# A change to a kernel

A Trainium2 kernel in Tile for eight cores. Each change is traced through the code before it is run; then its result is given, and at the end why.

## The inputs

From the reference program:

~~~python
kernel_name = 'mk_macaron_d1_jaxref_r4_dad05e'
~~~

The reference program's inputs, by name, type and shape, before any split over the cores:

~~~text
L0_attn_x: bfloat16 [8, 512, 512]
L0_attn_qkv_w: bfloat16 [1536, 512]
L0_attn_qkv_norm_w: bfloat16 [512]
L0_attn_proj_w: bfloat16 [512, 512]
L0_attn_proj_norm_w: bfloat16 [512]
L0_attn_norm_w: bfloat16 [512]
L0_attn_s: bfloat16 [16]
L0_ffn_W1: bfloat16 [2048, 512]
L0_ffn_W2: bfloat16 [512, 2048]
L0_ffn_W3: bfloat16 [2048, 512]
~~~

## The kernel

This version passes the check below.

~~~python
import math
import numpy as np
import ml_dtypes
from concourse import mybir, bass
from concourse.libnrt import PhysicalAddress, get_dma_mask_from_physical, logical_to_physical_core_id
BF = mybir.dt.bfloat16
F32 = mybir.dt.float32
AF = mybir.ActivationFunctionType
ALU = mybir.AluOpType
ET = mybir.EngineType
AX = mybir.AxisListType
GROUPS = [list(range(8))]
EPS_F32 = float(np.finfo(np.float32).eps)
def input_shard_spec():
    eight = ("core_a", "core_b", "hbm")
    return {
        "L0_attn_x": (eight, None, None),
        "L0_ffn_W2": (eight, None),
    }
def _consts():
    i = np.arange(128)
    c = np.zeros((128, 648), np.float32)
    pc = np.array([[bin(a & b).count("1") for b in i] for a in i])
    c[:, 0:128] = 1.0 - 2.0 * (pc % 2)
    c[:, 128:256] = np.maximum(i[None, :] - i[:, None], 0)
    c[:, 256:384] = np.where(i[None, :] >= i[:, None], 0.0, 1e30)
    c[:, 384:512] = (i[None, :] // 32) == (i[:, None] // 32)
    c[:, 512:640] = i[None, :]
    c[:, 640:644] = (i[:, None] // 32) == np.arange(4)[None, :]
    c[:, 644] = 128 - i
    c[0:64, 645] = 1.0
    c[64:128, 646] = 1.0
    return c.astype(ml_dtypes.bfloat16)
def kernel(tc, ins, outs):
    nc = tc.nc
    x_d = ins["L0_attn_x"]
    w1_d, w2_d, w3_d = ins["L0_ffn_W1"], ins["L0_ffn_W2"], ins["L0_ffn_W3"]
    qkv_d, proj_d = ins["L0_attn_qkv_w"], ins["L0_attn_proj_w"]
    out = outs[0]
    V, S, G, T = nc.vector, nc.scalar, nc.gpsimd, nc.tensor
    with tc.sbuf_pool(name="one", bufs=1) as one, tc.sbuf_pool(name="wk", bufs=2) as wk, \
            tc.sbuf_pool(name="sm", bufs=4) as sm, tc.psum_pool(name="ps", bufs=1) as ps, \
            tc.manual_schedule(engines={ET.PE, ET.Activation, ET.DVE, ET.Pool}):
        def pA(name="pa"):
            return ps.tile([128, 512], F32, name=name, tag="a", bufs=4)
        def pM(name="pm"):
            return ps.tile([128, 512], F32, name=name, tag="m", bufs=2)
        def pT(name="pt"):
            return ps.tile([128, 4, 128], BF, name=name, tag="t", bufs=2)
        xt = one.tile([128, 4, 512], BF, name="xt")
        wlT = one.tile([128, 2, 2, 4, 128], BF, name="wlT")
        ident_t = one.tile([128, 128], BF, name="ident")
        cst = one.tile([128, 648], BF, name="cst")
        s_bc = one.tile([128, 16], BF, name="s_bc")
        rA = one.tile([128, 4, 2, 8, 64], BF, name="rA")
        rB = one.tile([128, 8, 2, 4, 128], BF, name="rB")
        rC = one.tile([128, 4, 2, 8, 32], BF, name="rC")
        rW2 = one.tile([128, 8, 16, 64], BF, name="rW2")
        rQ = one.tile([128, 8, 4, 256], BF, name="rQ")
        rS = one.tile([128, 8, 2], F32, name="rS")
        rQf = rQ[:].rearrange("p r a b -> p (r a b)")
        pieces = [(0, 0, 512), (1, 0, 512), (2, 0, 512), (3, 0, 256), (3, 256, 256)]
        rO = [rQf[:, i * 3584:(i + 1) * 3584].rearrange("p (r d) -> p r d", r=7) for i in range(2)]
        rO += [one.tile([128, 7, w], BF, name=f"rO{a}_{b}")[:] for a, b, w in pieces[2:]]
        x1 = [one.tile([128, 512], F32, name=f"x1_{t}") for t in range(4)]
        x3 = [one.tile([128, 512], BF, name=f"x3_{t}") for t in range(4)]
        xnT = [one.tile([128, 4, 512], BF, name=f"xnT{i}") for i in range(2)]
        xnT.append(xnT[0])
        hid = one.tile([128, 16, 512], BF, name="hid")
        maskT = one.tile([128, 16, 128], BF, name="maskT")
        lamq = one.tile([128, 4, 128], BF, name="lamq")
        lam2 = one.tile([128, 20], F32, name="lam2")
        strhs = one.tile([128, 4, 2], BF, name="strhs")
        mhalf = one.tile([128, 2], F32, name="mhalf")
        st_cm = tc.sbuf_pool(name="st", bufs=1)
        stp = st_cm.__enter__()
        wl = stp.tile([128, 2, 2, 512], BF, name="wl")
        shA = stp.tile([128, 512], BF, name="shA")
        shB = stp.tile([128, 2, 512], BF, name="shB")
        shC = stp.tile([128, 512], BF, name="shC")
        shQ = stp.tile([128, 2, 512], BF, name="shQ")
        wv = stp.tile([128, 128], BF, name="wv")
        ident = ident_t[:]
        hmat = cst[:, 0:128]
        diff = cst[:, 128:256]
        cmask = cst[:, 256:384]
        bm4 = cst[:, 384:512].unsqueeze(1).to_broadcast([128, 4, 128])
        ramp = cst[:, 512:640]
        sel = cst[:, 640:644]
        xv = x_d[0].rearrange("(t p) d -> p t d", p=128)
        idr = nc.inline_tensor(np.eye(128).astype(ml_dtypes.bfloat16), name="ident_table")
        cdr = nc.inline_tensor(_consts(), name="cst_table")
        def rows(w, a, b):
            return w[a:b, :].rearrange("(t p) d -> p t d", p=128)
        S.preload_act_table(AF.Silu)
        nc.sync.dma_start(out=xt[:, 0, :], in_=xv[:, 0, :])
        nc.scalar.dma_start(out=ident_t[:], in_=idr[:, :])
        nc.sync.dma_start(out=xt[:, 1, :], in_=xv[:, 1, :])
        for q, i in ((nc.scalar, 0), (nc.sync, 1)):
            q.dma_start(out=wl[:, i:i + 1, 0, :], in_=rows(w1_d, i * 128, i * 128 + 128))
            q.dma_start(out=wl[:, i:i + 1, 1, :], in_=rows(w3_d, i * 128, i * 128 + 128))
        nc.scalar.dma_start(out=xt[:, 2:4, :], in_=xv[:, 2:4, :])
        pid = nc.sync.partition_id()
        for i, w in enumerate((w1_d, w3_d)):
            nc.sync.dma_start(out=shA[64 * i:64 * i + 64, :], in_=w[bass.ds(pid * 64 + 256, 64), :])
        for i, w in enumerate((w1_d, w3_d)):
            nc.sync.dma_start(out=shB[:, i, :], in_=w[bass.ds(pid * 128 + 768, 128), :])
        for i, w in enumerate((w1_d, w3_d)):
            nc.sync.dma_start(out=shC[32 * i:32 * i + 32, :], in_=w[bass.ds(pid * 32 + 1792, 32), :])
        def evac(eng, o, i):
            if eng is S:
                S.activation(o, i, AF.Copy)
            else:
                eng.tensor_copy(o, i)
        def stats(src, mv):
            st = sm.tile([128, 6], F32, name="st")
            V.bn_stats(st[:], src)
            V.bn_aggr(mv, st[:])
        def rpow(o, i):
            G.tensor_tensor(o, i, mhalf[:, 0:i.shape[1]], op=ALU.pow)
        def normalize(src, mean, r):
            xn = wk.tile([128, 512], BF, name="xn", bufs=3)
            V.tensor_scalar(xn[:], src, mean, r, op0=ALU.subtract, op1=ALU.mult)
            return xn
        early = [(("t", 2), ("m", 2), ("a", 4), ("a", 4)), 0]
        def transp4(src):
            tag, bufs = early[0][early[1] % len(early[0])]
            early[1] += 1
            p = ps.tile([128, 4, 128], BF, name="pnt", tag=tag, bufs=bufs)
            for dt in range(4):
                n = src.shape[0]
                T.transpose(p[:, dt, 0:n], src[:, dt * 128:(dt + 1) * 128], ident[0:n, 0:n])
            return p
        def w13(ht, m, dt):
            if ht < 2:
                return wlT[:, ht, m, dt, :]
            if ht < 6:
                return rA[:, dt, m, 2 * (ht - 2):2 * (ht - 2) + 2, :].rearrange("p r c -> p (r c)")
            if ht < 14:
                return rB[:, ht - 6, m, dt, :]
            return rC[:, dt, m, 4 * (ht - 14):4 * (ht - 14) + 4, :].rearrange("p r c -> p (r c)")
        def act_mul(o, pl, pg):
            sg = wk.tile([128, 512], BF, name="sg", bufs=3)
            S.activation(sg[:], pg[:], AF.Silu)
            v = (lambda a: a.rearrange("p (k n) -> p k n", k=o.shape[1])) if len(o.shape) == 3 else (lambda a: a)
            V.tensor_tensor(o, v(pl[:]), v(sg[:]), op=ALU.mult)
        def up_part(pp, k, c, c0=0):
            for m in (0, 1):
                for dt in range(4):
                    T.matmul(pp[m][:, k * 256 + c * 128:k * 256 + c * 128 + 128], w13(k, m, dt),
                             xnT[0][:, dt, c0 + c * 128:c0 + c * 128 + 128], start=(dt == 0), stop=(dt == 3))
        def up_quad(xT, t, q):
            cs = slice(t * 128, (t + 1) * 128)
            pg, pl = pA("pg"), pA("pl")
            for m, p in ((0, pg), (1, pl)):
                for k in range(4):
                    for dt in range(4):
                        T.matmul(p[:, k * 128:(k + 1) * 128], w13(4 * q + k, m, dt), xT[:, dt, cs],
                                 start=(dt == 0), stop=(dt == 3))
            act_mul(hid[:, 4 * q:4 * q + 4, cs], pl, pg)
        def up_full(xT, ht):
            pg, pl = pA("pg"), pA("pl")
            for m, p in ((0, pg), (1, pl)):
                for dt in range(4):
                    T.matmul(p[:], w13(ht, m, dt), xT[:, dt, :], start=(dt == 0), stop=(dt == 3))
            act_mul(hid[:, ht, :], pl, pg)
        def down(t, a=0, w=512, p=None, hs=range(16)):
            p = p or pM("pd")
            for h in hs:
                T.matmul(p[:, 0:w], hid[:, h, t * 128:(t + 1) * 128], rW2[:, a // 64:(a + w) // 64, h, :],
                         start=(h == 0), stop=(h == 15))
            return p
        def local_tile(ht, m, eng):
            p = transp4(wl[:, ht, m, :])
            evac(eng, wlT[:, ht, m, :, :], p[:])
        with tc.collective(replica_groups=GROUPS, shared_outs=[rA[:], rB[:], rC[:]], sems=3) as cc:
            sA, sB, sC = cc.sems
            def bcast(dst, src, sem, buf, pat="R p f -> S p R f", cc=cc):
                cc.remote_dma_broadcast_einops(dst, src, remote_sem=sem, repeat=pat)
                cc.wait_inc(sem, 16, acquire=[buf])
            G.memset(mhalf[:], -0.5)
            G.memset(shC[64:128, :], 0.0)
            G.memset(wv[:], 0.0)
            onef = stp.tile([128, 128], F32, name="onef")
            G.memset(onef[:], 1.0)
            warm = one.tile([128, 128], BF, name="warm")
            V.memset(warm[:], 0.0)
            pw = pM("pwarm")
            for _ in range(30):
                T.matmul(pw[:, 0:128], warm[:], warm[:], start=True, stop=True)
            mv = one.tile([128, 4, 2], F32, name="mv")
            v2 = one.tile([128, 4], F32, name="v2")
            rr0 = one.tile([128, 4], F32, name="rr0")
            def bn(i):
                st = sm.tile([128, 6], F32, name="st")
                V.bn_stats(st[:], xt[:, i, :])
                return st
            def ln_stats(i, st=None):
                V.bn_aggr(mv[:, i, :], (st or bn(i))[:])
                V.tensor_scalar(v2[:, i:i + 1], mv[:, i, 1:2], 1e-5, None, op0=ALU.add)
                rpow(rr0[:, i:i + 1], v2[:, i:i + 1])
            def ln_norm(i):
                return normalize(xt[:, i, :], mv[:, i, 0:1], rr0[:, i:i + 1])
            def xfin(i, xn, eng):
                p = transp4(xn[:])
                evac(eng, xnT[0][:, :, i * 128:(i + 1) * 128], p[:])
            ln_stats(0)
            local_tile(0, 0, S)
            pw10 = transp4(wl[:, 1, 0, :])
            local_tile(0, 1, S)
            ln_stats(1)
            xn0 = ln_norm(0)
            evac(V, wlT[:, 1, 0, :, :], pw10[:])
            xn1 = ln_norm(1)
            xfin(0, xn0, V)
            st2 = bn(2)
            pw11 = transp4(wl[:, 1, 1, :])
            xfin(1, xn1, S)
            ln_stats(2, st2)
            early[0] = early[0][0:2]
            h0, h1 = (pA("pg0"), pA("pl0")), (pA("pg1"), pA("pl1"))
            up_part(h0, 0, 0)
            wa = stp.tile([128, 4, 128], BF, name="wa")
            p = transp4(shA[:])
            evac(S, wlT[:, 1, 1, :, :], pw11[:])
            evac(S, wa[:], p[:])
            bcast(rA[:].rearrange("p a m r c -> p (a m) r c"), wa[:].rearrange("p a (m c) -> p (a m) c", c=64),
                  sA, rA[:], "R p a c -> S p a R c")
            ln_stats(3)
            for b in (shQ, cst):
                G.memset(b[0:1, 0:1] if b is not shQ else b[0:1, 0, 0:1], 0.0)
            nc.sync.dma_start(out=shQ[:, 0, :], in_=qkv_d[bass.ds(pid * 128, 128), :])
            nc.sync.dma_start(out=shQ[0:64, 1, :], in_=qkv_d[bass.ds(pid * 64 + 1024, 64), :])
            nc.sync.dma_start(out=shQ[64:128, 1, :], in_=proj_d[bass.ds(pid * 64, 64), :])
            nc.sync.dma_start(out=cst[:], in_=cdr[:, :])
            nc.sync.dma_start(out=s_bc[:], in_=ins["L0_attn_s"][None, :].to_broadcast([128, 16]))
            for i, k in enumerate(("L0_attn_qkv_norm_w", "L0_attn_norm_w", "L0_attn_proj_norm_w")):
                nc.sync.dma_start(out=wv[4 * i:4 * i + 4, :], in_=ins[k].rearrange("(g p) -> g p", p=128))
            up_part(h0, 0, 1)
            wb = stp.tile([128, 2, 4, 128], BF, name="wb")
            for m in range(2):
                p = transp4(shB[:, m, :])
                evac(S, wb[:, m, :, :], p[:])
                if m == 0:
                    up_part(h0, 1, 0)
            bcast(rB[:].rearrange("p r a b c -> p r (a b c)"), wb[:].rearrange("p a b c -> p (a b c)"), sB, rB[:])
            xn2 = ln_norm(2)
            xn3 = ln_norm(3)
            xfin(2, xn2, V)
            up_part(h0, 1, 1)
            xfin(3, xn3, V)
            wc = stp.tile([128, 4, 64], BF, name="wc")
            pc = transp4(shC[:])
            act_mul(hid[:, 0:2, 0:256], h0[1], h0[0])
            evac(S, wc[:], pc[:, :, 0:64])
            bcast(rC[:].rearrange("p a m r c -> p (a m) r c"), wc[:].rearrange("p a (m c) -> p (a m) c", c=32),
                  sC, rC[:], "R p a c -> S p a R c")
            for c in range(2):
                for k in range(2):
                    up_part(h1, k, c, 256)
            act_mul(hid[:, 0:2, 256:512], h1[1], h1[0])
            early[0] = early[0][0:1]
            up_full(xnT[0], 2)
            up_full(xnT[0], 3)
            ab = one.tile([128, 2], F32, name="ab")
            sums = one.tile([128, 2], F32, name="sums")
            gs = one.tile([128, 2], F32, name="gs")
            gq = one.tile([128, 2], F32, name="gq")
            th = one.tile([128, 2, 2], F32, name="th")
            w2t = stp.tile([128, 1024], BF, name="w2t")
            hA = stp.tile([128, 1024], F32, name="hA")
            hB = stp.tile([128, 1024], F32, name="hB")
            w2p = stp.tile([128, 1024], BF, name="w2p")
            wqT = stp.tile([128, 4, 256], BF, name="wqT")
            wq3 = stp.tile([128, 4, 256], BF, name="wq3")
            wcol = one.tile([128, 12], F32, name="wcol")
            wf = one.tile([128, 2, 4], F32, name="wf")
            arg = stp.tile([128, 20, 128], F32, name="arg")
            arg2 = stp.tile([128, 20], F32, name="arg2")
            spx = stp.tile([128, 4, 4], F32, name="spx")
            sp = stp.tile([128, 4], F32, name="sp")
            lnb = one.tile([128, 1], F32, name="lnb")
            G.memset(lnb[:], -0.5 * math.log(32.0))
            def bg_sums():
                for i in range(2):
                    jk = wk.tile([128, 512], BF, name="jk", bufs=1)
                    S.activation(jk[:], shQ[:, i, :], AF.Abs, accum_out=ab[:, i:i + 1])
                V.scalar_tensor_tensor(sums[:, 0:1], ab[:, 1:2], cst[:, 645:646], ab[:, 0:1], op0=ALU.mult, op1=ALU.add)
                V.tensor_tensor(sums[:, 1:2], ab[:, 1:2], cst[:, 646:647], op=ALU.mult)
            def bg_w2b():
                for q in range(2):
                    p = pM("ph")
                    T.matmul(p[:], hmat, w2t[:, q * 512:(q + 1) * 512], start=True, stop=True)
                    S.activation(hA[:, q * 512:(q + 1) * 512], p[:], AF.Copy, scale=0.5 / math.sqrt(2048.0))
            def bg_w2c(lv):
                src, dst = ((hA, hB), (hB, hA), (hA, hB), (hB, w2p))[lv]
                y = 64 << lv
                sv = src[:].rearrange("p (x two y) -> p x two y", two=2, y=y)
                dv = dst[:].rearrange("p (x two y) -> p x two y", two=2, y=y)
                V.tensor_tensor(dv[:, :, 0, :], sv[:, :, 0, :], sv[:, :, 1, :], op=ALU.add)
                V.tensor_tensor(dv[:, :, 1, :], sv[:, :, 0, :], sv[:, :, 1, :], op=ALU.subtract)
                if lv == 3:
                    bcast(rW2[:].rearrange("p r a b -> p r (a b)"), w2p[:], s2, rW2[:], cc=c2)
            def bg_wcol():
                pw = pT("pwv")
                T.transpose(pw[:, 0, :], wv[:], ident)
                V.tensor_copy(wcol[:], pw[:, 0, 0:12])
                V.memset(strhs[:], 1.0)
                V.tensor_tensor(strhs[:, :, 1], wcol[:, 4:8], wcol[:, 4:8], op=ALU.mult)
            def bg_gs():
                V.tensor_reduce(gs[:], rS[:].rearrange("p r k -> p k r"), axis=AX.X, op=ALU.add)
            def bg_g():
                p = pM("pgs")
                T.matmul(p[:, 0:2], onef[:], gs[:], start=True, stop=True)
                V.tensor_scalar(gq[:, 0:1], p[:, 0:1], 1.0 / (1536 * 512), 1e-5, op0=ALU.mult, op1=ALU.max)
                V.tensor_scalar(gq[:, 1:2], p[:, 1:2], 1.0 / (512 * 512), 1e-5, op0=ALU.mult, op1=ALU.max)
                V.tensor_scalar(th[:, 0, :], gq[:], 0.5, None, op0=ALU.mult)
                V.tensor_scalar(th[:, 1, :], gq[:], -0.5, None, op0=ALU.mult)
                V.tensor_scalar(wf[:, 0, :], wcol[:, 0:4], gq[:, 0:1], None, op0=ALU.mult)
                V.scalar_tensor_tensor(wf[:, 1, :], wcol[:, 4:8], gq[:, 1:2], wcol[:, 8:12], op0=ALU.mult, op1=ALU.mult)
            def bg_tern(k):
                c0, c1 = ((0, 192), (192, 256))[k]
                lt = stp.tile([128, 4, 192], BF, name=f"lt{k}")
                lv = lt[:, :, 0:c1 - c0]
                V.tensor_scalar(lv, wqT[:, :, c0:c1], th[:, 1, k:k + 1], None, op0=ALU.is_lt)
                V.scalar_tensor_tensor(lv, wqT[:, :, c0:c1], th[:, 0, k:k + 1], lv, op0=ALU.is_gt, op1=ALU.subtract)
                V.tensor_tensor(wq3[:, :, c0:c1], lv, wf[:, k, :].unsqueeze(2).to_broadcast([128, 4, c1 - c0]), op=ALU.mult)
                if k == 1:
                    bcast(rQ[:].rearrange("p r a b -> p r (a b)"), wq3[:].rearrange("p a b -> p (a b)"), sQ, rQ[:], cc=c2)
            def bg_tab0():
                V.tensor_tensor(spx[:], s_bc[:].rearrange("p (g j) -> p g j", j=4),
                                sel.unsqueeze(1).to_broadcast([128, 4, 4]), op=ALU.mult)
                V.tensor_reduce(sp[:], spx[:], axis=AX.X, op=ALU.add)
                V.tensor_tensor(arg2[:, 0:16], s_bc[:], cst[:, 644:645].to_broadcast([128, 16]), op=ALU.mult)
                V.tensor_scalar(arg2[:, 16:20], sp[:], 128.0, None, op0=ALU.mult)
            def bg_tab1(g):
                G.tensor_tensor(arg[:, 4 * g:4 * g + 4, :], diff.unsqueeze(1).to_broadcast([128, 4, 128]),
                                s_bc[:, 4 * g:4 * g + 4].unsqueeze(2).to_broadcast([128, 4, 128]), op=ALU.mult)
            def bg_causal(g):
                G.tensor_tensor(arg[:, 4 * g:4 * g + 4, :], arg[:, 4 * g:4 * g + 4, :],
                                cmask.unsqueeze(1).to_broadcast([128, 4, 128]), op=ALU.add)
            def bg_tab3():
                G.tensor_tensor(arg[:, 16:20, :], ramp.unsqueeze(1).to_broadcast([128, 4, 128]),
                                sp[:].unsqueeze(2).to_broadcast([128, 4, 128]), op=ALU.mult)
            def tab_exp():
                S.activation(lam2[:], arg2[:], AF.Exp, scale=-1.0)
                S.activation(lamq[:], arg[:, 16:20, :], AF.Exp, bias=lnb[:], scale=-1.0)
                S.activation(maskT[:], arg[:, 0:16, :], AF.Exp, bias=lnb[:], scale=-1.0)
                S.preload_act_table(AF.Silu)
            def bg_zero():
                for r in rO[2:]:
                    G.memset(r, 0.0)
            bg = {
                4: [bg_wcol], 5: [bg_sums, bg_zero],
                7: [bg_w2b, lambda: bg_w2c(0)], 8: [lambda: bg_w2c(1)], 9: [bg_gs, lambda: bg_w2c(2)],
                10: [lambda: bg_w2c(3), bg_g, lambda: bg_tern(0)],
                11: [lambda: bg_tern(1), bg_tab0, lambda: bg_tab1(0)],
                12: [lambda: bg_tab1(1), lambda: bg_causal(0)], 13: [lambda: bg_tab1(2), lambda: bg_causal(1)],
                14: [lambda: bg_tab1(3), lambda: bg_causal(2)], 15: [lambda: bg_causal(3), bg_tab3],
            }
            def ups(a, b):
                for ht in range(a, b):
                    up_full(xnT[0], ht)
                    for f in bg.get(ht, ()):
                        f()
            hold = one.tile([1, 2], BF, name="hold")
        nc.sync.dma_start_transpose(out=w2t[:].rearrange("p (a d) -> p a d", d=64), in_=w2_d[:, :])
        for i in range(2):
            nc.sync.dma_start_transpose(out=wqT[:, :, i * 128:(i + 1) * 128], in_=shQ[:, i, :])
        ups(4, 8)
        G.tensor_copy(hold[:, 0:1], hid[0:1, 6, 511:512])
        with tc.collective(replica_groups=GROUPS, shared_outs=[rW2[:], rQ[:], rS[:]], sems=3) as c2:
            s2, sQ, sS = c2.sems
            bcast(rS[:], sums[:], sS, rS[:], cc=c2)
            ups(8, 16)
        def chain(p, t, res, rr=None):
            if rr is None:
                V.tensor_tensor(x1[t][:], p[:], res, op=ALU.add)
            else:
                V.scalar_tensor_tensor(x1[t][:], p[:], rr, res, op0=ALU.mult, op1=ALU.add)
            mvt = sm.tile([128, 2], F32, name="mvt")
            vt = sm.tile([128, 1], F32, name="vt")
            rt = sm.tile([128, 1], F32, name="rt")
            stats(x1[t][:], mvt[:])
            if rr is None:
                V.tensor_scalar(vt[:], mvt[:, 1:2], 1.0 + EPS_F32, EPS_F32 * 1e-5, op0=ALU.mult, op1=ALU.add)
            else:
                V.tensor_scalar(vt[:], mvt[:, 1:2], 1e-5, None, op0=ALU.add)
            rpow(rt[:], vt[:])
            mr_[t] = (mvt, rt)
        def norm(t):
            mvt, rt = mr_[t]
            xn_[t] = normalize(x1[t][:], mvt[:, 0:1], rt[:])
        def fin(dst, t):
            nc.sync.dma_start_transpose(out=dst[:, :, t * 128:(t + 1) * 128], in_=xn_[t][:])
        xn_, mr_ = {}, {}
        p = down(0)
        chain(p, 0, xt[:, 0, :])
        tab_exp()
        norm(0)
        st_cm.__exit__(None, None, None)
        at_cm = tc.sbuf_pool(name="at", bufs=1, reuse_waits="tile")
        atp = at_cm.__enter__()
        qT = atp.tile([128, 4, 512], BF, name="qT")
        kT = atp.tile([128, 4, 4, 128], BF, name="kT")
        ql = atp.tile([128, 4, 512], BF, name="ql")
        vs = [atp.tile([128, 512], BF, name=f"vs{c}") for c in range(4)]
        vl = [atp.tile([128, 16, 32], BF, name=f"vl{c}") for c in range(3)]
        kn = [atp.tile([128, 4, 128], BF, name=f"kn{c}") for c in range(3)]
        oT = [atp.tile([128, 4, 128], BF, name=f"oT{c}") for c in range(4)]
        Sb = [atp.tile([128, 4, 128], BF, name=f"Sb{c}") for c in range(3)]
        Sd = [atp.tile([128, 4, 128], BF, name=f"Sd{c}") for c in range(2)]
        sTs = {}
        pss = {}
        pos = {}
        osqs = {}
        rrs = {}
        def CS(c):
            return slice(c * 128, (c + 1) * 128)
        def qk(t, parts=(1, 0)):
            for part in parts:
                dstT = (qT[:, :, CS(t)], kT[:, t, :, :])[part]
                p = pM("pqk")
                for i in range(4):
                    for ct in range(4):
                        T.matmul(p[:, i * 128:(i + 1) * 128], rQ[:, part * 4 + i, ct, 0:128], xnT[1][:, ct, CS(t)],
                                 start=(ct == 0), stop=(ct == 3))
                evac(S, dstT, p[:].rearrange("p (k n) -> p k n", k=4))
        def qlam(c):
            V.tensor_tensor(ql[:, :, CS(c)], qT[:, :, CS(c)], lamq[:], op=ALU.mult)
        def vproj(c):
            p = pM("pv")
            for ct in range(4):
                T.matmul(p[:], xnT[1][:, ct, CS(c)], rQ[:, :, ct, 128:192], start=(ct == 0), stop=(ct == 3))
            evac(S, vs[c][:], p[:])
            if c < 3:
                G.tensor_tensor(vl[c][:], vs[c][:].rearrange("p (h e) -> p h e", e=32),
                                lam2[:, 0:16].unsqueeze(2).to_broadcast([128, 16, 32]), op=ALU.mult)
        def ktr(c):
            nc.sync.dma_start_transpose(out=kn[c][:], in_=kT[:, c, :, :].rearrange("p g n -> p (g n)"))
        def score(c, first=2):
            sT = wk.tile([128, 4, 4, 128], BF, name="sT")
            sTs[c] = sT
            pp = [pA("psc") for _ in range(4)]
            for g in range(4):
                for j in range(4):
                    T.matmul(pp[j][:, g * 128:(g + 1) * 128], kT[32 * j:32 * j + 32, c, g, :],
                             qT[32 * j:32 * j + 32, g, CS(c)], start=True, stop=True)
            pss[c] = pp
            for j in range(first):
                score1(c, j)
        def score1(c, j):
            V.tensor_tensor(sTs[c][:, j, :, :], pss[c][j][:].rearrange("p (g t) -> p g t", g=4), maskT[:, j::4, :],
                            op=ALU.mult)
        def score2(c, j):
            raw = wk.tile([128, 4, 128], BF, name="raw", bufs=3)
            evac(S, raw[:], pss[c][j][:].rearrange("p (g t) -> p g t", g=4))
            (G if j == 3 else V).tensor_tensor(sTs[c][:, j, :, :], raw[:], maskT[:, j::4, :], op=ALU.mult)
        def omat(c):
            po = pM("po")
            if c > 0:
                for g in range(4):
                    T.matmul(po[:, g * 128:(g + 1) * 128], Sb[c - 1][:, g, :], ql[:, g, CS(c)], start=(g == 0), stop=False,
                             skip_group_check=True)
            for g in range(4):
                for j in range(4):
                    T.matmul(po[32 * j:32 * j + 32, g * 128:(g + 1) * 128], vs[c][:, (g * 4 + j) * 32:(g * 4 + j + 1) * 32],
                             sTs[c][:, j, g, :], start=(c == 0), stop=True, skip_group_check=True)
            po4 = po[:].rearrange("p (g t) -> p g t", g=4)
            osq = wk.tile([128, 4, 128], BF, name="osq")
            osqs[c] = osq
            S.activation(osq[:], po4, AF.Square)
            evac(S, oT[c][:], po4)
        def kvmat(c):
            pkv = ps.tile([128, 512], F32, name="pkv", tag="t", bufs=2)
            vlv = vl[c][:].rearrange("p h e -> p (h e)")
            for g in range(4):
                T.matmul(pkv[:, g * 128:(g + 1) * 128], kn[c][:, g, :], vlv[:, g * 128:(g + 1) * 128], start=True, stop=True)
            pkv4 = pkv[:].rearrange("p (g t) -> p g t", g=4)
            if c == 0:
                V.tensor_tensor(Sb[c][:], pkv4, bm4, op=ALU.mult)
            else:
                V.tensor_tensor(Sb[c][:], pkv4, bm4, op=ALU.mult)
                V.tensor_tensor(Sb[c][:], Sb[c][:], Sd[c - 1][:], op=ALU.add)
            if c < 2:
                G.tensor_tensor(Sd[c][:], Sb[c][:], lam2[:, 16:20].unsqueeze(2).to_broadcast([128, 4, 128]), op=ALU.mult)
        def ostat(c):
            pst = ps.tile([128, 2], F32, name="pst", tag="t", bufs=2)
            for g in range(4):
                T.matmul(pst[:], osqs[c][:, g, :], strhs[:, g, :], start=(g == 0), stop=(g == 3))
            u = sm.tile([128, 1], F32, name="u")
            rr = sm.tile([128, 1], F32, name="rr")
            V.tensor_scalar(u[:], pst[:, 0:1], EPS_F32 / 512, EPS_F32 * 1e-6, op0=ALU.mult, op1=ALU.add)
            V.scalar_tensor_tensor(u[:], pst[:, 1:2], 1.0 / 512, u[:], op0=ALU.mult, op1=ALU.add)
            rpow(rr[:], u[:])
            rrs[c] = rr
        def oproj(c):
            pp = pM("pp")
            for g in range(4):
                T.matmul(pp[:], oT[c][:, g, :], rQ[:, :, g, 192:256], start=(g == 0), stop=(g == 3))
            chain(pp, c, x1[c][:], rrs[c][:])
        x2T = xnT[2]
        p = down(1)
        chain(p, 1, xt[:, 1, :])
        fin(xnT[1], 0)
        norm(1)
        p = down(2)
        chain(p, 2, xt[:, 2, :])
        fin(xnT[1], 1)
        qk(0)
        vproj(0)
        norm(2)
        ktr(0)
        score(0)
        score2(0, 3)
        score2(0, 2)
        p = down(3)
        chain(p, 3, xt[:, 3, :])
        fin(xnT[1], 2)
        qk(1)
        vproj(1)
        norm(3)
        qlam(1)
        ktr(1)
        kvmat(0)
        fin(xnT[1], 3)
        omat(0)
        score(1)
        qk(2, (1,))
        ostat(0)
        score2(1, 3)
        qk(2, (0,))
        score2(1, 2)
        vproj(2)
        qlam(2)
        ktr(2)
        kvmat(1)
        omat(1)
        score(2, 1)
        score2(2, 3)
        oproj(0)
        score2(2, 2)
        score2(2, 1)
        ostat(1)
        qk(3, (1,))
        norm(0)
        qk(3, (0,))
        qlam(3)
        omat(2)
        score(3)
        fin(x2T, 0)
        score2(3, 3)
        oproj(1)
        kvmat(2)
        vproj(3)
        ostat(2)
        norm(1)
        score2(3, 2)
        up_quad(x2T, 0, 0)
        oproj(2)
        up_quad(x2T, 0, 1)
        fin(x2T, 1)
        norm(2)
        omat(3)
        up_quad(x2T, 0, 2)
        ostat(3)
        up_quad(x2T, 0, 3)
        oproj(3)
        fin(x2T, 2)
        up_quad(x2T, 1, 0)
        norm(3)
        up_quad(x2T, 1, 1)
        fin(x2T, 3)
        for q in range(2, 4):
            up_quad(x2T, 1, q)
        G.tensor_copy(hold[:, 1:2], hid[0:1, 15, 255:256])
        first = down(0)
        with tc.collective(replica_groups=GROUPS, shared_outs=rO, sems=9) as co:
            groups = (((1, 8, 1),),) * 3 + (((1, 4, 1), (4, 8, 1)), ((1, 3, 1), (4, 7, 1), (3, 8, 4)))
            base = (0, 1, 2, 3, 5)
            def send(n, a, w, last):
                t, a0, w0 = pieces[n]
                src = x3[t][:, a:a + w]
                ov = out.rearrange("r (t p) d -> t p r d", p=128)[t]
                for arm in tc.SwitchCoreId([ET.Pool, ET.SP], n=128):
                    r, first = arm.logical % 8, arm.logical - arm.logical % 8
                    phys = [logical_to_physical_core_id(first + i, 0, trn_type="TRN2") for i in range(8)]
                    pa = PhysicalAddress.from_phys(phys[0])
                    masks = [get_dma_mask_from_physical(q, phys[0]) for q in phys]
                    if r > 0:
                        k = [r in range(*g) for g in groups[n]].index(True)
                        co.remote_dma(rO[n][:, r - 1, a - a0:a - a0 + w], src, remote_sem=co.sems[base[n] + k],
                                      pid=pa.pnc, routing_id=pa.rid, dma_engine_mask=masks[r], local_sem=co.sems[-1])
                        if n == len(pieces) - 1 and last:
                            co.wait_inc(co.sems[-1], masks[r].bit_count() * sends, acquire_for_writing=[b[:] for b in x3])
                    elif last:
                        if n == 0:
                            co.wait_entry_barrier(synchronizes=[rO[0]])
                        bits = [m.bit_count() * w0 // w for m in masks]
                        nc.sync.dma_start(out=ov[:, 0, a0:a0 + w0], in_=x3[t][:, a0:a0 + w0])
                        for k, (lo, hi, st) in enumerate(groups[n]):
                            co.wait_inc(co.sems[base[n] + k], sum(bits[lo:hi:st]), acquire=[rO[n][:, lo - 1:hi - 1:st, :]])
                            nc.sync.dma_start(out=ov[:, lo:hi:st, a0:a0 + w0], in_=rO[n][:, lo - 1:hi - 1:st, :])
            sends = len(pieces) + 2
            def fdown(t, p0=None):
                todo = [(n, a) for n, (tt, a0, w0) in enumerate(pieces) if tt == t
                        for a in range(a0, a0 + w0, 128 if t == 3 else w0)]
                w = 128 if t == 3 else pieces[todo[0][0]][2]
                ahead = {}
                if t == 3:
                    for (n, a), k in zip(todo, (12, 4)):
                        ahead[a] = down(t, a, w, hs=range(k)), k
                for n, a in todo:
                    p = down(t, a, w, ahead[a][0], range(ahead[a][1], 16)) if a in ahead else p0 or down(t, a, w)
                    V.tensor_tensor(x3[t][:, a:a + w], p[:, 0:w], x1[t][:, a:a + w], op=ALU.add)
                    send(n, a, w, a + w == sum(pieces[n][1:]))
            fdown(0, first)
            for q in range(4):
                up_quad(x2T, 2, q)
            fdown(1)
            up_quad(x2T, 3, 0)
            fdown(2)
            for q in range(1, 4):
                up_quad(x2T, 3, q)
            fdown(3)
        at_cm.__exit__(None, None, None)
~~~

## The check

Each version is built for the chip and then run in the instruction-level simulator with its race detector on. The run must end, and the outputs must be finite and agree with the reference within bounds. A version can fail by a data race, a semaphore race, a deadlock, NaN or inf, wrong values, a read of memory that it has not written, or a refusal by the build. The simulator fills memory that was never written with NaN and refuses most reads of bytes that still belong to an earlier tile. Tile gives a tile its slot at its first write; tiles of one tag take their slots in the order in which the code first writes them, while other ready work may be reordered; a deadlock over slots is found when the kernel is built.

## Change 1, to the kernel above

~~~diff
--- before.py
+++ after.py
@@ -197,8 +197,7 @@
                 return st
             def ln_stats(i, st=None):
                 V.bn_aggr(mv[:, i, :], (st or bn(i))[:])
-                V.tensor_scalar(v2[:, i:i + 1], mv[:, i, 1:2], 1e-5, None, op0=ALU.add)
-                rpow(rr0[:, i:i + 1], v2[:, i:i + 1])
+                G.tensor_scalar(rr0[:, i:i + 1], mv[:, i, 1:2], 1e-5, -0.5, op0=ALU.add, op1=ALU.pow)
             def ln_norm(i):
                 return normalize(xt[:, i, :], mv[:, i, 0:1], rr0[:, i:i + 1])
             def xfin(i, xn, eng):
~~~

### Trace

1. The diff has one hunk, inside `ln_stats(i, st=None)`. It removes the VectorE add of 1e-5 into `v2[:, i:i + 1]` and the call `rpow(rr0[:, i:i + 1], v2[:, i:i + 1])`. It adds one `G.tensor_scalar` that reads `mv[:, i, 1:2]`, adds 1e-5, raises to -0.5 and writes `rr0[:, i:i + 1]`. Buffers touched are `mv` [128,4,2], `v2` [128,4] and `rr0` [128,4], all F32 in the `one` pool. No PSUM bank, explicit semaphore or rotating tag is touched directly.

2. Values. The old pair gave `v2 = var + 1e-5` and then `v2 ** mhalf`, where `rpow` reads `mhalf[:, 0:1]`, set by `G.memset(mhalf[:], -0.5)`. The new form applies op0 with the first scalar and op1 with the second: `(var + 1e-5) ** -0.5`. For var = 1.0 both give about 0.999995. Operand order matters for `pow`: in the old form input 0 was the base and `mhalf` the exponent. In the new form the running value is the base and -0.5 the exponent, the same roles. The intermediate is fp32 in both, so at most a last-bit rounding could differ, and `normalize` then rounds to bf16.

3. Can the base be zero or negative and make NaN? `bn_aggr` writes mean and variance into `mv[:, i, :]`; index 1 is the variance, which is non-negative apart from rounding, and 1e-5 is added before the power. The base is as positive as before the change.

4. Operand legality. The input is `mv[:, i, 1:2]`, shape [128,1], and the output is `rr0[:, i:i + 1]`, shape [128,1], both F32 in SBUF. The Trainium skill's GPSIMD page forbids PSUM operands to that engine; neither operand is in PSUM. For i = 0, 1 and 3 the byte offsets in `mv` are 4, 12 and 28, and in `rr0` 0, 4 and 12, all multiples of 4. Both begin at partition 0 and cover 128 partitions.

5. Is `pow` accepted in a tensor-with-scalar instruction on GpSimd? The kernel already runs `G.tensor_tensor(..., op=ALU.pow)` there, so the engine evaluates that operation in another instruction form. Two-op scalar forms with immediates appear only on `V`, such as `V.tensor_scalar(u[:], ..., op0=ALU.mult, op1=ALU.add)`. The skill does not say whether this form takes `pow` on GpSimd. No printed line refuses it, so this remains a residual risk of a build refusal.

6. Ordering. Before: V `bn_aggr`, V add, G pow, V normalize. After: V `bn_aggr`, G add-and-pow, V normalize. The new cross-engine edge is from `mv` on VectorE to GpSimd. Tile tracks read-after-write through tile accesses and emits the semaphores, so G's read waits for `bn_aggr`. `ln_norm` then reads `rr0[:, i:i + 1]` on V, ordered after G's write as before. The `mv` columns differ for i = 0 to 3, and each is written once, so no later write meets an outstanding read.

7. Queue order under `manual_schedule`. The G instruction occupies the place where the `rpow` stood. For i = 0 its predecessors on Pool include the memsets of `mhalf`, `shC`, `wv` and `onef`, none waiting on V. For i = 2, `ln_stats(2, st2)` waits on V's `bn_aggr`, which needs `xt` and `st2` only. For i = 3, the instruction stands after the first `bcast` and before the one-element memsets of `shQ` and `cst`; the old pow at that place depended on the same `bn_aggr` through the add. One link leaves the chain and none is added, so a cycle cannot arise from it.

8. The removed block. The V add carried no wait used by anything else: `v2` had one reader, the removed `rpow`. `v2 = one.tile(...)` is still declared but now neither written nor read, so it takes no slot and no unwritten bytes are read. `mhalf` is still used by `rpow` in `chain` and `ostat`, so its memset stays needed and present. The `st` tag keeps its four buffers, and its release depends on `bn_aggr` alone, as before.

9. Weighing. Values, shapes, ordering and slots all hold. The riskiest new access is GpSimd's direct read of `mv[:, i, 1:2]`, closed by the tracked dependency on `V.bn_aggr(mv[:, i, :], ...)`. The remaining doubt is the engine's acceptance of the fused `pow`, with no printed line against it. The version is expected to pass.

Verdict before the run: it passes the check (chance of passing: 83 in 100).

### Result

The version was refused by the build.

~~~text
AssertionError: tensor_scalar on nc.gpsimd: op0=add and op1=pow must each be one of bypass, add, subtract, mult, max, min, is_equal, is_gt, is_ge, is_le, is_lt, the Pool engine's TENSOR_SCALAR op set (neuron-cc: NCC_IXCG966 "Instruction engine check failed (Pool)"; a bit-vector op pair is a Vector-engine-only form there, NCC_IBIR766). not_equal and the bit-vector ops run on nc.vector.tensor_scalar; divide, pow, mod and abs_max on neither engine's tensor_scalar
~~~

## Trying a fix

The message refuses `tensor_scalar` on `nc.gpsimd` with `op0=add` and `op1=pow`: `add` is in the Pool engine's listed set, while `pow` is on neither engine's `tensor_scalar`. The line the change added in `ln_stats`, `G.tensor_scalar(rr0[:, i:i + 1], ..., op0=ALU.add, op1=ALU.pow)`, is the only printed use of that form. Step 5 left this open as a doubt and inferred too much from `G.tensor_tensor(..., op=ALU.pow)`, which is another instruction form. A repair has to leave both the add and the power off VectorE, as the change intended, and write `pow` in the accepted form. So the add stays on GpSimd, writing `v2[:, i:i + 1]`, and `rpow` raises it through `mhalf`. Moving the fused line to `V` would be refused too.

~~~diff
--- before.py
+++ after.py
@@ -198,5 +198,6 @@
             def ln_stats(i, st=None):
                 V.bn_aggr(mv[:, i, :], (st or bn(i))[:])
-                G.tensor_scalar(rr0[:, i:i + 1], mv[:, i, 1:2], 1e-5, -0.5, op0=ALU.add, op1=ALU.pow)
+                G.tensor_scalar(v2[:, i:i + 1], mv[:, i, 1:2], 1e-5, None, op0=ALU.add)
+                rpow(rr0[:, i:i + 1], v2[:, i:i + 1])
             def ln_norm(i):
                 return normalize(xt[:, i, :], mv[:, i, 0:1], rr0[:, i:i + 1])
~~~

The Pool `tensor_scalar` now carries only `add`, which the message lists, and `rpow` is the form that passed before. The new dependency is GpSimd reading `v2` after GpSimd wrote it, on the same partitions and tracked by Tile. Values and slots match the original kernel, and both instructions stand where the old `rpow` stood, so no cycle over queues arises. A small risk remains that the one-scalar form on Pool meets another build rule. Chance of passing: 94 in 100.

The patched version passed the check.

The run confirms that the build accepts `add` alone in GpSimd's `tensor_scalar`, with `rpow` after it, and that the check passes; the patched version was not run on a chip. The patch cures the fault for the check: the add stays off VectorE, as the change intended. It gives up the fusion into one GpSimd instruction and keeps `v2` in use. The code shows no other place to mend.

## Why change 1 failed

The rule that decides comes from the build's own message: an op has to belong to the set of the instruction form on the engine that issues it. Here it depends only on the engine, the form and the ops, so the call in `ln_stats(0)` already breaks it. Before the change the power went out as `G.tensor_tensor(o, i, mhalf[:, 0:i.shape[1]], op=ALU.pow)`, a form that takes it, and the add was a separate instruction.

On a chip. The build refuses this version, so no program exists and nothing reaches a chip.

The trace in hindsight. Step 5 went wrong. It asked the right question, whether `pow` is "accepted in a tensor-with-scalar instruction on GpSimd", then closed it with "No printed line refuses it, so this remains a residual risk".

The kernel before the change gave a strong hint, not a proof. `rpow` reads a constant tile, filled by `G.memset(mhalf[:], -0.5)`, to supply an exponent that a scalar immediate would supply if the form took `pow`. Every `tensor_scalar` there is issued on `V`, and none of them uses `pow`; `ln_stats`, `chain` and `ostat` all split the add from the power.

Step 9 repeats the gap by naming the read of `mv` as the riskiest access. The ordering, offset and queue findings of steps 4, 6 and 7 do not bear on the refusal. The patched version keeps GpSimd's direct read of `mv[:, i, 1:2]` after `bn_aggr`, and it passed.

To carry over. When an edit fuses two ops into `tensor_scalar` or moves it to GpSimd, check each op against that instruction form's own set for that engine: `pow` built in GpSimd `tensor_tensor` and was refused in `tensor_scalar`, which the message says holds on VectorE too.
